# A change to a kernel

A Trainium2 kernel in raw Bass. Each change is traced through the code before it is run; then its result is given, and at the end why.

## The inputs

From the reference program:

~~~python
kernel_name = 'mk_lm_tower_d1_tok_ids768_r4_78b94b'
~~~

The reference program's inputs, by name, type and shape:

~~~text
x: int32 [16, 128]
mask_BS_i1_0: int32 [16, 128]
L0_tok_word_emb: float32 [50257, 192]
L0_tok_pos_emb: float32 [512, 192]
L0_tok_type_emb: float32 [2, 192]
L0_tok_ln_gamma: float32 [192]
L0_tok_ln_beta: float32 [192]
L0_attn_w_qkv: float32 [576, 192]
L0_attn_w_proj: float32 [192, 192]
L0_attn_b_proj: float32 [192]
L0_ffn_Wsc: float32 [192, 4]
L0_ffn_bsc: float32 [4]
L0_ffn_W1c: float32 [4, 192, 768]
L0_ffn_b1c: float32 [4, 768]
L0_ffn_W2c: float32 [4, 768, 192]
L0_ffn_b2c: float32 [4, 192]
L0_ffn_Wsu: float32 [192, 4]
L0_ffn_bsu: float32 [4]
L0_ffn_W1u: float32 [4, 192, 768]
L0_ffn_b1u: float32 [4, 768]
L0_ffn_W2u: float32 [4, 768, 192]
L0_ffn_b2u: float32 [4, 192]
~~~

## The kernel

This version passes the check below. Parts that the changes do not touch are left out, as marked.

~~~python
from contextlib import ExitStack
import concourse.bass as bass
from concourse import mybir
F32 = mybir.dt.float32
F16 = mybir.dt.float16
BF16 = mybir.dt.bfloat16
I32 = mybir.dt.int32
ALU = mybir.AluOpType
ACT = mybir.ActivationFunctionType
AX = mybir.AxisListType.X
ds = bass.ds
P = 128
SEQS = 16
NT = SEQS
N = NT * P
D = 192
D2 = D - P
DX = 2 * P
# ... lines 19 to 22 left out
QC = CH * P
F = 768
FC = F // P
E = 4
CAP = N // E
TC = NT + E - 1
TU = (N - CAP) // P + E - 1
TT = TC + TU
EPS = 1e-5
XS = 2.0 ** 11
QS = 2.0 ** 4
VS = 2.0 ** -3
# ... lines 35 to 55 stand in the diff
        def sem(name):
            return ctx.enter_context(nc.semaphore(name))
        ident = sb("ident", [P, P], F32)
        before = sb("before", [P, P], F16)
        ones = sb("ones", [P, P], F16)
# ... lines 61 to 63 left out
        minus_half = sb("minus_half", [P, 1], F32)
# ... lines 65 to 71 stand in the diff
        pos_sb = sb("pos_sb", [P, D], F32)
# ... lines 73 to 78 left out
        b1_sb = sb("b1_sb", [P, 2 * E, FC], F32)
        b2_sb = sb("b2_sb", [P, 2 * E, D], F32)
        AC = 2 * QC + D + D
        w_hi = sb("w_hi", [P, AC], F16)
        w_lo = sb("w_lo", [P, AC], F16)
# ... lines 84 to 91 stand in the diff
        h = sb("h", [P, 2, D], F32)
# ... lines 93 to 105 left out
        k_lo = sb("k_lo", [P, 2, QC], F16)
        v_sb = sb("v_sb", [P, 2, HEADS, HD + 1], F32)
        rawmax = sb("rawmax", [P, RG, CH], F32)
        negmax = sb("negmax", [P, RG, CH], F32)
# ... lines 110 to 118 stand in the diff
        R2 = NT * 2
# ... lines 120 to 128 left out
        oh = sb("oh", [P, R2, E], F16)
# ... lines 130 to 142 stand in the diff
        tiles_i = sb("tiles_i", [P, E], I32)
        ends = sb("ends", [P, 3, 2 * E], F32)
        ge = sb("ge", [P, TC, E - 1], F32)
        tile_e = sb("tile_e", [P, TC], F32)
# ... lines 147 to 157 left out
        st = stage[:, :, :].rearrange("p a n -> p (a n)")
        oh_s = st[:, 0:N // 2].bitcast(F16).rearrange("p (t s) -> p t s", t=NT)
        at0 = N // 2 + 3 * F
# ... lines 161 to 164 left out
        out_f = sb("out_f", [P, TC], F32)
        experts = sb("experts", [1, TT], I32)
        idx_in = sb("idx_in", [P, TT], I32)
        idx_out = sb("idx_out", [P, TT], I32)
# ... lines 169 to 188 stand in the diff
        s_warm = sem("s_warm")
# ... lines 190 to 208 left out
        s_r = sem("s_r")
# ... lines 210 to 225 stand in the diff
        def has_piece(i):
            return within(i, 4 * E)
# ... lines 228 to 253 stand in the diff
            sp.dma_start(ids_sb[:, :], ids).then_inc(s_ids, 16)
            sp.dma_start(types_sb[:, :], types).then_inc(s_emb, 16)
            sp.dma_start(wide(ty[:, :, :]), type_emb.broadcast_to([P, 2 * D])).then_inc(s_emb, 16)
            sp.dma_start(pos_sb[:, :], pos).then_inc(s_emb, 16)
            sp.dma_start(st[:, 0:AC], wqkvp[0]).then_inc(s_wqkv, 16)
            sp.dma_start(st[:, AC:2 * AC], wqkvp[1]).then_inc(s_wqkv, 16)
            sp.dma_start(gamma_sb[:, :], gamma.broadcast_to([P, D])).then_inc(s_small, 16)
# ... lines 261 to 271 left out
            def body(i, par):
                if has_piece(i + 1) and not (isinstance(i, int) and i < 0):
                    upto(sp, s_esplit, i)
                    load_piece(i + 1, 1 - par)
                if within(i - 2, NT):
                    b = i - 2
                    sp.wait_ge(s_h2, b + 1)
                    upto(sp, s_out0, 16 * b)
                    sp.dma_start(out[ds(b * P, P), :], h2[:, par, :]).then_inc(s_out0, 16)
                    sp.wait_ge(s_xn2, 2 * b + 2)
                    upto(sp, s_x, 16 * b)
# ... lines 283 to 303 stand in the diff
                               base=0, pattern=[[1, P]], channel_multiplier=-1).then_inc(s_const, 1)
            pool.wait_ge(s_const, 3)
            pool.memset(low_rows[P // 2:P, :], XS).then_inc(s_const, 1)
            pool.wait_ge(s_const, 4)
            pool.iota(low_heads_i[:, :], pattern=[[0, 1]], base=0, channel_multiplier=1).then_inc(s_const, 1)
            pool.wait_ge(s_emb, 16 * 3)
            pool.tensor_tensor(pos_sb[:, :], pos_sb[:, :], ty[:, 0, :], ALU.add).then_inc(s_pt, 1)
# ... lines 311 to 362 left out
            steps(pool, body)
            pool.iota(iota_s[:, :], pattern=[[1, P]], base=0, channel_multiplier=0,
                      allow_small_or_imprecise_dtypes=True).then_inc(s_const, 1)
            pool.iota(iota_t[:, :], pattern=[[1, TC]], base=0, channel_multiplier=0,
# ... lines 367 to 399 stand in the diff
            act_e.wait_ge(s_const, 5)
            act_e.activation(w_hi[:, :], st[:, 0:AC], ACT.Copy, scale=XS).then_inc(s_whi, 1)
            act_e.activation(w_tmp[:, :], st[:, AC:2 * AC], ACT.Copy, scale=low_rows[:, :]).then_inc(s_whi, 1)
            act_e.activation(q_low[0:1, 0:1], ident[0:1, 0:1], ACT.Exp).then_inc(s_warm, 1)
            act_e.wait_ge(s_warm, 1)
            act_e.wait_ge(s_dconst, 1)
            def body(i, par):
                def exps(r):
                    if within(i, NT):
                        act_e.wait_ge(s_nmax, 2 * i + r // 2 + 1)
                        upto(act_e, s_PT[r], i)
                        for c in range(CH):
                            ins = act_e.activation(probs[:, r, c, :], bank[:, r, c * P:(c + 1) * P], ACT.Exp,
                                                   bias=negmax[:, r, c:c + 1], scale=SCORE)
                        ins.then_inc(s_P[r], 1)
                def evac_pt(r):
                    if within(i, NT):
                        act_e.wait_ge(s_PT[r], i + 1)
                        upto(act_e, s_O, i)
                        act_e.activation(probs_t[:, r, :, :].rearrange("p c k -> p (c k)"),
                                         bank[:, r, 0:QC], ACT.Copy).then_inc(s_PTe[r], 1)
                if within(i - 4, NT):
                    act_e.wait_ge(s_X2, i - 3)
                    upto(act_e, s_VY, i + 1)
                    act_e.activation(x2t[:, :, :].rearrange("p a t -> p (a t)"), bank[:, X2_BANK, 0:DX],
# ... lines 425 to 437 stand in the diff
                    act_e.wait_ge(s_K, i + 2)
                    act_e.activation(k_hi[:, 1 - par, :], bank[:, T_BANK, 0:QC], ACT.Copy,
                                     scale=UN * QS).then_inc(s_khi, 1)
                exps(2)
                if within(i + 1, NT):
                    act_e.wait_ge(s_Q, i + 2)
                    upto(act_e, s_q, i + 1)
                    act_e.activation(q_low[:, :], bank[:, Q_BANK, 0:QC], ACT.Copy,
                                     scale=low_heads[:, :]).then_inc(s_qlow, 1)
# ... lines 447 to 450 left out
                if within(i + 2, NT + 3):
                    act_e.wait_ge(s_T, i + 3)
                    upto(act_e, s_VY, i + 2)
                    lo, hi = (0 if within(i + 2, NT) else DX), (2 * DX if within(i - 1, NT) else DX)
                    act_e.activation(t_hi[:, lo:hi], bank[:, T_BANK, lo:hi], ACT.Copy, scale=XS).then_inc(s_Thi, 1)
                evac_pt(3)
# ... lines 457 to 496 stand in the diff
            dve.wait_ge(s_const, 5)
# ... lines 498 to 501 left out
            dve.tensor_scalar(low_heads[:, :], low_heads_i[:, :], UN * QS / HD, None, ALU.mult).then_inc(s_dconst, 1)
# ... lines 503 to 515 left out
            def body(i, par):
# ... lines 517 to 578 left out
                if within(i - 2, NT):
# ... lines 580 to 582 left out
                    stt(out=h2[:, par, :], in0=bank[:, V_BANK, D:2 * D], scalar=UN / VS,
                        in1=wide(hb[:, ds((i - 2) % 4, 1), :]), op0=ALU.mult, op1=ALU.add).then_inc(s_h2, 1)
                if within(i - 4, NT):
                    dve.tensor_copy(wide(logits[:, ds(i - 4, 1), :]),
                                    bank[:, V_BANK, QC:QC + 2 * E]).then_inc(s_lg, 1)
                if within(i - 2, NT):
# ... lines 589 to 597 stand in the diff
                    bn_stats(0, we[:, 1 - par, :], s_word, 16 * (j + 2))
                if within(j, NT + 3):
                    dve.wait_ge(s_Thi, i + 3)
                    lo, hi = (0 if within(j, NT) else DX), (2 * DX if within(i - 1, NT) else DX)
                    stt(out=t_lo[:, lo:hi], in0=bank[:, T_BANK, lo:hi], scalar=XS, in1=t_hi[:, lo:hi],
                        op0=ALU.mult, op1=ALU.subtract).then_inc(s_Tlo, 1)
# ... lines 604 to 609 left out
            count = [1]
            def own(*written):
                for ins in written:
                    ins.then_inc(s_r, 1)
                count[0] += len(written)
                dve.wait_ge(s_r, count[0])
# ... lines 616 to 618 left out
            spread = lambda t, n: t.unsqueeze(2).broadcast_to([P, n, E])
            own(dve.tensor_tensor(logits[:, :, :], logits[:, :, :],
                                  br_sb[:, :].unsqueeze(1).broadcast_to([P, NT, 2 * E]), ALU.add))
            dve.tensor_reduce(top[:, :], by_router, AX, ALU.max).then_inc(s_rd, 1)
            dve.wait_ge(s_rd, NT + 1)
            own(dve.tensor_tensor(lg[:, :, :], by_router, spread(top[:, :], R2), ALU.subtract))
            dve.wait_ge(s_ex, 1)
            own(dve.tensor_reduce(den[:, :], ex[:, :, :], AX, ALU.add))
            own(dve.reciprocal(rec[:, :], den[:, :]))
# ... lines 628 to 634 stand in the diff
                dve.tensor_tensor(seen[:, 0, :], eq[:, :, 1], eq[:, :, 0], ALU.max),
                dve.reciprocal(pm_rec[:, :], pmax[:, :]))
            own(dve.tensor_tensor(oh[:, :, 2], eq[:, :, 2], seen[:, 0, :], ALU.is_gt),
                dve.tensor_tensor(seen[:, 1, :], eq[:, :, 2], seen[:, 0, :], ALU.max),
# ... lines 639 to 647 stand in the diff
            def route_in(u):
# ... lines 649 to 659 stand in the diff
                n_t, t0 = (TC, 0) if u == 0 else (TU, TC)
                dve.wait_ge(s_ohx, u + 1)
                own(dve.tensor_reduce(valid[:, :], ohx[:, 0:NT, :], AX, ALU.add))
                own(dve.tensor_tensor(tokv[:, :], token1[:, :], valid[:, :], ALU.mult),
                    dve.tensor_tensor(scv[:, :], scale_r[:, :, u], valid[:, :], ALU.mult))
                dve.wait_ge(s_pre, u + 1)
# ... lines 666 to 680 left out
            def route_one_hots(u):
                n_t = TC if u == 0 else TU
                own(dve.tensor_copy(slot_i[:, :], slot[:, :]))
                own(dve.tensor_scalar(slot_hi[:, :], slot_i[:, :], 7, None, ALU.logical_shift_right),
                    dve.tensor_scalar(slot_lo[:, :], slot_i[:, :], P - 1, None, ALU.bitwise_and))
                own(dve.tensor_copy(slot_hf[:, :], slot_hi[:, :]),
                    dve.tensor_copy(slot_lf[:, :], slot_lo[:, :]))
                own(dve.tensor_tensor(oh_t[:, :, 0:n_t], slot_hf[:, :].unsqueeze(2).broadcast_to([P, NT, n_t]),
                                      iota_t[:, 0:n_t].unsqueeze(1).broadcast_to([P, NT, n_t]), ALU.is_equal),
                    dve.tensor_tensor(oh_s[:, :, :], slot_lf[:, :].unsqueeze(2).broadcast_to([P, NT, P]),
                                      iota_s[:, :].unsqueeze(1).broadcast_to([P, NT, P]), ALU.is_equal))
                for a, value in enumerate((tokv, scv)):
                    ins = dve.tensor_tensor(oh_m[:, :, a, 0:n_t], oh_t[:, :, 0:n_t],
                                            value[:, :].unsqueeze(2).broadcast_to([P, NT, n_t]), ALU.mult)
                ins.then_inc(s_perm, 1)
            def route_out(u):
                n_t, t0 = (TC, 0) if u == 0 else (TU, TC)
                dve.wait_ge(s_inv, u + 1)
                own(dve.tensor_copy(inv[:, :, 0:n_t],
                                    bank[:, 7, 256:256 + 2 * n_t].rearrange("p (a t) -> p a t", a=2)))
                dve.tensor_scalar(idx_in[:, t0:t0 + n_t], inv[:, 0, 0:n_t], -1.0, 0.0, ALU.add,
                                  ALU.max).then_inc(s_route, 1)
                own(dve.tensor_scalar(empty[:, 0:n_t], inv[:, 0, 0:n_t], 0.0, float(2 * N), ALU.is_equal, ALU.mult),
                    dve.tensor_copy(slot_scale[:, t0:t0 + n_t], inv[:, 1, 0:n_t]))
                own(stt(out=out_f[:, 0:n_t], in0=inv[:, 0, 0:n_t], scalar=-1.0, in1=empty[:, 0:n_t],
                        op0=ALU.add, op1=ALU.add))
                dve.tensor_copy(idx_out[:, t0:t0 + n_t], out_f[:, 0:n_t]).then_inc(s_route_out, 1)
            route_in(0)
# ... lines 709 to 753 stand in the diff
            pe.wait_ge(s_wsplit, 2)
            def transposed(b, at, rows):
                pe.transpose(bank[:, b, at:at + P], rows[:, 0:P], ident[:, :])
                return pe.transpose(bank[:, b, at + P:at + DX], rows[:, P:DX], ident[:, :])
            def five(out_ap, terms):
                for n, (lhs, rhs) in enumerate(terms):
                    ins = pe.matmul(out_ap, lhs, rhs, start=(n == 0), stop=(n == 4))
                return ins
            def parts(col, n):
                return w_hi[:, col:col + n], w_lo[:, col:col + n], w_mix[:, col:col + n]
            def body(i, par):
# ... lines 765 to 870 left out
                weighted(2)
# ... lines 872 to 889 stand in the diff
                at = bank[:, 7, 256:256 + 2 * n_t].rearrange("p (a t) -> p a t", a=2)
# ... lines 891 to 953 stand in the diff
    import numpy as np
    import concourse.bacc as bacc
    from concourse import mybir as mb
# ... lines 957 to 973 left out
    wr = np.concatenate([a["L0_ffn_Wsc"], a["L0_ffn_Wsu"]], axis=1)
    laid["wr"] = halves(wr).transpose(1, 0, 2)
    laid["br"] = np.concatenate([a["L0_ffn_bsc"], a["L0_ffn_bsu"]])[None]
    w1 = np.concatenate([a["L0_ffn_W1c"], a["L0_ffn_W1u"]])
# ... lines 978 to 984 left out
    arrays, args = {}, []
    for name in _ORDER:
        arrays[f"in_{name}"] = np.ascontiguousarray(laid[name])
# ... lines 988 to 994 stand in the diff
    return got.reshape(SEQS, P, D)
~~~

## The check

Each version is built for the chip and then run in the instruction-level simulator with its race detector on. The run must end, and the outputs must be finite and agree with the reference within bounds. A version can fail by a data race, a semaphore race, a deadlock, NaN or inf, wrong values, a read of memory that it has not written, or a refusal by the build. The simulator fills memory that was never written with NaN and refuses most reads of bytes that still belong to an earlier tile.

## Change 1, to the kernel above

~~~diff
--- before.py
+++ after.py
@@ -35,21 +35,24 @@
 GS = 2.0 ** 6
 UN = 1.0 / (XS * XS)
 SCORE = HD ** -0.5 / (QS * QS)
-TIE = 2.0 ** -28
-LOWER = 1.0 - 2.0 ** -24
 WE = 2 * F + FC * D
+W1 = 3 * F
+W2 = FC * D
+EW = W1 + 2 * W2
+LEVELS = 7
+STEPS = 15
+AHEAD = 4
+GB = AHEAD + 2
+YB = 3
 def upto(engine, semaphore, count):
     if not isinstance(count, int) or count > 0:
         engine.wait_ge(semaphore, count)
-def stages(first, second, swapped):
-    for stage in ((second, first) if swapped else (first, second)):
-        stage()
 def clip(count, most):
     return min(count, most) if isinstance(count, int) else count
 def within(i, n):
     return not isinstance(i, int) or 0 <= i < n
 def build(nc, ids, types, word, pos, type_emb, gamma, beta, wqkvp, b_proj,
-          wr, br, wexp, b1, b2, xrows, prow_dram, out):
+          wr, br, wexp, b1, b2, xrows, out):
     with ExitStack() as ctx:
         def sb(name, shape, dt):
             return ctx.enter_context(nc.sbuf_tensor(name, shape, dt))
@@ -65,7 +68,7 @@
         iota_s = sb("iota_s", [P, P], F32)
         iota_t = sb("iota_t", [P, TC], F32)
         token1 = sb("token1", [P, NT], F32)
-        tie = sb("tie", [P, P], BF16)
+        iota_m = sb("iota_m", [P, STEPS], F32)
         ids_sb = sb("ids_sb", [P, NT], I32)
         types_sb = sb("types_sb", [P, NT], I32)
         types_f = sb("types_f", [P, NT], F32)
@@ -84,8 +87,8 @@
         w_mix = sb("w_mix", [P, AC], F16)
         w_tmp = sb("w_tmp", [P, AC], F16)
         stage = sb("stage", [P, 2, WE], F32)
-        e_hi = sb("e_hi", [P, 2 * E, WE], F16)
-        e_lo = sb("e_lo", [P, 2 * E, WE], F16)
+        e_w = sb("e_w", [P, 2 * E, EW], F16)
+        w1 = sb("w1", [P, 2, W1], F16)
         piece_cols = ((0, 2 * F), (2 * F, WE))
         we = sb("we", [P, 2, D], F32)
         hg = sb("hg", [P, D], F32)
@@ -110,9 +113,12 @@
         probs = sb("probs", [P, RG, CH, P], F32)
         probs_t = sb("probs_t", [P, RG, CH, P], F32)
         rden = sb("rden", [P, HEADS, 1], F32)
-        HS = F + 4 * DX + 3 * D
-        hs = sb("hs", [P, HS], F32)
-        h2 = hs[:, 0:2 * D].rearrange("p (a d) -> p a d", a=2)
+        h2 = sb("h2", [P, 2, D], F32)
+        xg = sb("xg", [P, GB, DX], F32)
+        xg_hi = sb("xg_hi", [P, 2, DX], F16)
+        xg_lo = sb("xg_lo", [P, 2, DX], F16)
+        yb = sb("yb", [P, D], F32)
+        y = sb("y", [P, YB, D], F32)
         xn2 = sb("xn2", [P, 2, DX], F32)
         x2t = sb("x2t", [P, 2, P], F32)
         logits = sb("logits", [P, NT, 2 * E], F32)
@@ -130,13 +136,16 @@
         pm_rec = sb("pm_rec", [P, R2], F32)
         scale = sb("scale", [P, R2], F32)
         pm_c = sb("pm_c", [P, NT], F32)
-        pmt = sb("pmt", [NT, P], F32)
-        prow = sb("prow", [P, N], F32)
-        crow = sb("crow", [P, N], F32)
-        pml = sb("pml", [NT, P], F32)
-        less = sb("less", [P, 2, N], F16)
-        rank4 = sb("rank4", [P, NT, E], F32)
-        rank = sb("rank", [P, NT], F32)
+        keys = sb("keys", [P, NT, E], F32)
+        cand = sb("cand", [P, 2, E, STEPS], F32)
+        passed = sb("passed", [P, 2, E, STEPS + 1], F32)
+        above = sb("above", [P, 2, NT, E * STEPS], F16)
+        over = sb("over", [P, NT, E], F16)
+        under = sb("under", [P, NT, E], F32)
+        same = sb("same", [P, NT, E], F32)
+        rkx = sb("rkx", [P, NT + 1, E], F16)
+        n_over = sb("n_over", [P, E], F32)
+        late = sb("late", [P, 3, NT, E], F32)
         dropped = sb("dropped", [P, NT], F32)
         ohx = sb("ohx", [P, NT + 1, E], F16)
         tot = sb("tot", [P, E], F32)
@@ -169,20 +178,16 @@
         slot_scale = sb("slot_scale", [P, TT], F32)
         act = st[:, N // 2:N // 2 + 2 * F].rearrange("p (a f) -> p a f", a=2)
         act_hi = st[:, N // 2 + 2 * F:N // 2 + 3 * F].bitcast(F16).rearrange("p (a f) -> p a f", a=2)
-        act_lo = hs[:, 0:F].bitcast(F16).rearrange("p (a f) -> p a f", a=2)
-        xg = hs[:, F:F + 2 * DX].rearrange("p (a d) -> p a d", a=2)
-        xg_hi = hs[:, F + 2 * DX:F + 3 * DX].bitcast(F16).rearrange("p (a d) -> p a d", a=2)
-        xg_lo = hs[:, F + 3 * DX:F + 4 * DX].bitcast(F16).rearrange("p (a d) -> p a d", a=2)
-        yb = hs[:, F + 4 * DX:F + 4 * DX + D]
-        y = hs[:, F + 4 * DX + D:F + 4 * DX + 3 * D].rearrange("p (a d) -> p a d", a=2)
+        at1 = at0 + 2 * NT * TC
+        act_lo = st[:, at1:at1 + F].bitcast(F16).rearrange("p (a f) -> p a f", a=2)
         bank = ctx.enter_context(nc.psum_tensor("bank", [P, 8, 512], F32))
         V_BANK, X2_BANK, T_BANK, Q_BANK = 4, 5, 6, 7
         s_ids, s_emb, s_small, s_wqkv, s_biases, s_b2 = sem("s_ids"), sem("s_emb"), sem("s_small"), sem("s_wqkv"), sem("s_biases"), sem("s_b2")
         s_exp = [sem("s_exp0"), sem("s_exp1")]
         s_word = sem("s_word")
         s_out0, s_x = sem("s_out0"), sem("s_x")
-        s_pm_st, s_pm_ld = [sem("s_pm_st0"), sem("s_pm_st1")], sem("s_pm_ld")
-        s_gather, s_scatter = sem("s_gather"), sem("s_scatter")
+        s_gather = [sem(f"s_gather{n}") for n in range(GB)]
+        s_scatter = [sem(f"s_scatter{n}") for n in range(YB)]
         s_const, s_pconst, s_types, s_pt = sem("s_const"), sem("s_pconst"), sem("s_types"), sem("s_pt")
         s_dconst = sem("s_dconst")
         s_whi, s_wsplit, s_ehi, s_esplit = sem("s_whi"), sem("s_wsplit"), sem("s_ehi"), sem("s_esplit")
@@ -210,16 +215,16 @@
         s_ex = sem("s_ex")
         s_ohx, s_pre, s_perm, s_inv = sem("s_ohx"), sem("s_pre"), sem("s_perm"), sem("s_inv")
         s_route, s_route_out = sem("s_route"), sem("s_route_out")
-        s_pmc, s_pmT, s_pmt, s_pml = sem("s_pmc"), sem("s_pmT"), sem("s_pmt"), sem("s_pml")
-        s_crow, s_lt, s_less, s_cnt = sem("s_crow"), sem("s_lt"), sem("s_less"), sem("s_cnt")
+        s_above, s_cnt = sem("s_above"), sem("s_cnt")
+        s_rkx, s_rank = sem("s_rkx"), sem("s_rank")
+        s_w1 = sem("s_w1")
         s_XT, s_xhi, s_xlo = sem("s_XT"), sem("s_xhi"), sem("s_xlo")
         s_H = [sem("s_H0"), sem("s_H1")]
         s_g = [sem("s_g0"), sem("s_g1")]
         s_ghi, s_glo = sem("s_ghi"), sem("s_glo")
         s_Y, s_yb, s_y = sem("s_Y"), sem("s_yb"), sem("s_y")
-        N_CONST = 8
+        N_CONST = 9
         wide = lambda t: t.rearrange("p t d -> p (t d)")
-        all_hi, all_lo = wide(e_hi[:, :, :]), wide(e_lo[:, :, :])
         def steps(engine, body):
             for i in range(-2, NT + 4):
                 body(i, i % 2)
@@ -228,26 +233,12 @@
         def piece_at(i, par, tensor):
             a, b = piece_cols[par]
             return tensor[:, ds((i - par) * (WE // 2) + a, b - a)]
-        def late(t):
-            return isinstance(t, int) and t in (0, TC - 1, TC)
-        def slot_steps(engine, body, after, looked_up=None):
-            def lookup(first, n):
-                return nc.values_load_multi_w_load_instructions(
-                    experts[0:1, ds(first, n)], engines=[looked_up], min_val=0, max_val=2 * E - 1,
-                    skip_runtime_bounds_check_because="a count of E - 1 comparisons, plus 0 or E")[1]
-            def one(t, **kw):
-                e = (None, None)
-                if looked_up and 0 <= t <= TT:
-                    if t in (0, TC):
-                        engine.wait_ge(s_route, 1 + (t == TC))
-                    first = max(t - 1, 0)
-                    found = lookup(first, min(t, TT - 1) - first + 1)
-                    e = (found[0] if t > 0 else None, found[-1] if t < TT else None)
-                body(t, t % 2, e, **kw)
-            for t in range(-2, TT + 2):
-                one(t, ranks=t < NT)
-                if t in after:
-                    after[t]()
+        def lookup(engine, found, first, n):
+            got = nc.values_load_multi_w_load_instructions(
+                experts[0:1, ds(first, n)], engines=[engine], min_val=0, max_val=2 * E - 1,
+                skip_runtime_bounds_check_because="a count of E - 1 comparisons, plus 0 or E")[1]
+            for m in range(n):
+                found[first + m] = got[m]
         block = ctx.enter_context(nc.Block())
         @block.sync
         def _(sp):
@@ -283,21 +274,13 @@
                     sp.dma_start(xrows[ds(b * P, P), :], xn2[:, par, :]).then_inc(s_x, 16)
             steps(sp, body)
             sp.dma_start(wide(b2_sb[:, :, :]), b2.broadcast_to([P, 2 * E * D])).then_inc(s_b2, 16)
-            for row, (source, ready) in enumerate(((pmt, s_pmt), (pml, s_pml))):
-                sp.wait_ge(ready, 1)
-                sp.dma_start(prow_dram[row].rearrange("(i p) -> i p", p=P), source[:, :]).then_inc(s_pm_st[row], 16)
-            for row, to in enumerate((prow, crow)):
-                sp.wait_ge(s_pm_st[row], 16)
-                sp.dma_start(to[:, :], prow_dram[row:row + 1].broadcast_to([P, N])).then_inc(s_pm_ld, 16)
-            sp.wait_ge(s_pm_ld, 32)
         @block.gpsimd
         def _(pool):
             pool.memset(minus_half[:, :], -0.5).then_inc(s_const, 1)
             pool.memset(ident[:, :], 0.0).then_inc(s_pconst, 1)
             pool.memset(ones[:, :], 1.0).then_inc(s_pconst, 1)
-            pool.memset(tie[:, :], 0.0).then_inc(s_pconst, 1)
             pool.memset(low_rows[:, :], 0.0).then_inc(s_pconst, 1)
-            pool.wait_ge(s_pconst, 4)
+            pool.wait_ge(s_pconst, 3)
             pool.affine_select(out=ident[:, :], in_=ident[:, :], compare_op=ALU.not_equal, fill=1.0,
                                base=0, pattern=[[-1, P]], channel_multiplier=1).then_inc(s_const, 1)
             pool.affine_select(out=before[:, :], in_=ones[:, :], compare_op=ALU.is_gt, fill=0.0,
@@ -367,33 +350,38 @@
                       allow_small_or_imprecise_dtypes=True).then_inc(s_const, 1)
             pool.iota(token1[:, :], pattern=[[P, NT]], base=1, channel_multiplier=1,
                       allow_small_or_imprecise_dtypes=True).then_inc(s_const, 1)
-            pool.affine_select(out=tie[:, :], in_=tie[:, :], compare_op=ALU.is_ge, fill=TIE,
-                               base=0, pattern=[[-1, P]], channel_multiplier=1).then_inc(s_dconst, 1)
+            pool.iota(iota_m[:, :], pattern=[[1, STEPS]], base=1, channel_multiplier=0,
+                      allow_small_or_imprecise_dtypes=True).then_inc(s_const, 1)
             pool.wait_ge(s_x, 16 * NT)
             pool.wait_ge(s_word, 16 * NT)
             pool.wait_ge(s_out0, 16 * NT)
-            def tiles(t, par, e, ranks=False):
-                g = t + 2
-                if within(g, TT):
-                    if isinstance(g, int) and g in (0, TC):
-                        pool.wait_ge(s_route, 1 + (g == TC))
-                    upto(pool, s_gather, 16 * g)
-                    upto(pool, s_XT, g - 1)
-                    pool.indirect_dma_start(
-                        out=xg[:, par, :], out_offset=None, in_=xrows,
-                        in_offset=bass.IndirectOffsetOnAxis(ap=idx_in[:, g:g + 1], axis=0)).then_inc(s_gather, 16)
-                o = t - 2
-                if within(o, TT):
-                    if isinstance(o, int) and o in (0, TC):
-                        pool.wait_ge(s_route_out, 1 + (o == TC))
-                    upto(pool, s_scatter, 16 * o)
-                    pool.wait_ge(s_y, o + 1)
-                    pool.indirect_dma_start(
-                        out=out, out_offset=bass.IndirectOffsetOnAxis(ap=idx_out[:, o:o + 1], axis=0),
-                        in_=y[:, par, :], in_offset=None, bounds_check=N - 1, oob_is_err=False,
-                        compute_op=ALU.add).then_inc(s_scatter, 16)
-            slot_steps(pool, tiles, {})
-            pool.wait_ge(s_scatter, 16 * TT)
+            def gather(g):
+                if g in (0, TC):
+                    pool.wait_ge(s_route, 1 + (g == TC))
+                upto(pool, s_XT, g - GB + 1)
+                pool.indirect_dma_start(
+                    out=xg[:, g % GB, :], out_offset=None, in_=xrows,
+                    in_offset=bass.IndirectOffsetOnAxis(ap=idx_in[:, g:g + 1], axis=0)).then_inc(s_gather[g % GB], 16)
+            def scatter(o):
+                if o in (0, TC):
+                    pool.wait_ge(s_route_out, 1 + (o == TC))
+                if o == TC:
+                    for n in range(YB):
+                        pool.wait_ge(s_scatter[n], 16 * len(range(n, TC, YB)))
+                pool.wait_ge(s_y, o + 1)
+                pool.indirect_dma_start(
+                    out=out, out_offset=bass.IndirectOffsetOnAxis(ap=idx_out[:, o:o + 1], axis=0),
+                    in_=y[:, o % YB, :], in_offset=None, bounds_check=N - 1, oob_is_err=False,
+                    compute_op=ALU.add).then_inc(s_scatter[o % YB], 16)
+            for g in range(AHEAD):
+                gather(g)
+            for t in range(TT + 2):
+                if t + AHEAD < TT:
+                    gather(t + AHEAD)
+                if t >= 2:
+                    scatter(t - 2)
+            for n in range(YB):
+                pool.wait_ge(s_scatter[n], 16 * len(range(n, TT, YB)))
         @block.scalar
         def _(act_e):
             act_e.wait_ge(s_wqkv, 32)
@@ -425,13 +413,15 @@
                                      ACT.Copy).then_inc(s_x2t, 1)
                 if has_piece(i):
                     act_e.wait_ge(s_exp[par], 8 * (i - par) + 16)
-                    to, (a, b) = piece_at(i, par, all_hi), piece_cols[par]
+                    x, (a, b) = i // 2, piece_cols[par]
                     if par == 0:
-                        act_e.activation(to[:, 0:F], stage[:, 1, 0:F], ACT.Copy, scale=XS)
-                        act_e.activation(to[:, F:2 * F], stage[:, 1, F:2 * F], ACT.Copy,
+                        act_e.activation(e_w[:, x, 0:F], stage[:, 1, 0:F], ACT.Copy, scale=XS)
+                        act_e.activation(e_w[:, x, W1:W1 + F], stage[:, 1, F:2 * F], ACT.Copy,
                                          scale=low_rows[:, :]).then_inc(s_ehi, 1)
                     else:
-                        act_e.activation(to, stage[:, 1, a:b], ACT.Copy, scale=XS).then_inc(s_ehi, 1)
+                        act_e.wait_ge(s_esplit, i)
+                        act_e.activation(e_w[:, x, W1:W1 + W2], stage[:, 1, a:b], ACT.Copy,
+                                         scale=XS).then_inc(s_ehi, 1)
                 exps(0)
                 exps(1)
                 if within(i + 1, NT):
@@ -457,40 +447,38 @@
             steps(act_e, body)
             act_e.wait_ge(s_r, 3)
             act_e.activation(ex[:, :, :], lg[:, :, :], ACT.Exp).then_inc(s_ex, 1)
-            act_e.wait_ge(s_pmT, 1)
-            act_e.activation(pmt[:, :], bank[0:NT, 2, 0:P], ACT.Copy).then_inc(s_pmt, 1)
             act_e.activation(q_low[0:1, 0:1], ident[0:1, 0:1], ACT.Gelu).then_inc(s_warm, 1)
             act_e.wait_ge(s_warm, 2)
-            def tiles(t, par, e, ranks=False):
-                def next_rows():
-                    if within(t + 1, TT):
-                        act_e.wait_ge(s_XT, t + 2)
-                        upto(act_e, s_H[1], t)
-                        act_e.activation(xg_hi[:, 1 - par, :], bank[:, 4, 0:DX], ACT.Copy, scale=XS).then_inc(s_xhi, 1)
-                def this_tile():
-                    if within(t - 2, TT):
-                        o = t - 2
-                        if isinstance(o, int) and o in (0, TC):
-                            act_e.wait_ge(s_route_out, 1 + (o == TC))
-                        act_e.wait_ge(s_yb, o + 1)
-                        upto(act_e, s_scatter, 16 * (o - 1))
-                        act_e.activation(y[:, par, :], yb[:, :], ACT.Copy, scale=slot_scale[:, ds(o, 1)]).then_inc(s_y, 1)
-                    if within(t, TT):
-                        upto(act_e, s_glo, t - 1)
-                        for half in range(2):
-                            act_e.wait_ge(s_H[half], t + 1)
-                            for f in range(half * 3, half * 3 + 3):
-                                ins = act_e.activation(
-                                    act[:, par, f * P:(f + 1) * P],
-                                    bank[:, 2 * par + half, (f % 3) * P:(f % 3 + 1) * P],
-                                    ACT.Gelu, bias=b1_sb[:, ds(e[1], 1), f:f + 1].rearrange("p a b -> p (a b)"),
-                                    scale=UN)
-                            ins.then_inc(s_g[half], 1)
-                        act_e.wait_ge(s_g[1], t + 1)
-                        upto(act_e, s_Y, t - 1)
-                        act_e.activation(act_hi[:, par, :], act[:, par, :], ACT.Copy, scale=GS).then_inc(s_ghi, 1)
-                stages(next_rows, this_tile, late(t))
-            slot_steps(act_e, tiles, {}, mybir.EngineType.Activation)
+            def rows_hi(t):
+                act_e.wait_ge(s_XT, t + 1)
+                upto(act_e, s_H[1], t - 1)
+                act_e.activation(xg_hi[:, t % 2, :], bank[:, 4, 0:DX], ACT.Copy,
+                                 scale=XS).then_inc(s_xhi, 1)
+            found = {}
+            act_e.wait_ge(s_route, 1)
+            lookup(mybir.EngineType.Activation, found, 0, 2)
+            rows_hi(0)
+            for t in range(TT):
+                par = t % 2
+                if t + 1 == TC - 1:
+                    act_e.wait_ge(s_route, 2)
+                if t + 2 < TT:
+                    lookup(mybir.EngineType.Activation, found, t + 2, 1)
+                if t + 1 < TT:
+                    rows_hi(t + 1)
+                upto(act_e, s_glo, t - 1)
+                for half in range(2):
+                    act_e.wait_ge(s_H[half], t + 1)
+                    for f in range(half * 3, half * 3 + 3):
+                        ins = act_e.activation(
+                            act[:, par, f * P:(f + 1) * P],
+                            bank[:, 2 * par + half, (f % 3) * P:(f % 3 + 1) * P],
+                            ACT.Gelu, bias=b1_sb[:, ds(found[t], 1), f:f + 1].rearrange("p a b -> p (a b)"),
+                            scale=UN)
+                    ins.then_inc(s_g[half], 1)
+                act_e.wait_ge(s_g[1], t + 1)
+                upto(act_e, s_Y, t - 1)
+                act_e.activation(act_hi[:, par, :], act[:, par, :], ACT.Copy, scale=GS).then_inc(s_ghi, 1)
         @block.vector
         def _(dve):
             stt = dve.scalar_tensor_tensor
@@ -589,9 +577,15 @@
                     bn_stats(2, h2[:, par, :], s_h2, i - 1)
                 if has_piece(i):
                     dve.wait_ge(s_ehi, i + 1)
-                    a, b = piece_cols[par]
-                    stt(out=piece_at(i, par, all_lo), in0=stage[:, 1, a:b], scalar=XS,
-                        in1=piece_at(i, par, all_hi), op0=ALU.mult, op1=ALU.subtract).then_inc(s_esplit, 1)
+                    x, (a, b) = i // 2, piece_cols[par]
+                    if par == 0:
+                        high = e_w[:, x, 0:2 * W1].rearrange("p (n f) -> p n f", n=2)[:, :, 0:F]
+                        stt(out=e_w[:, x, F:W1].rearrange("p (n f) -> p n f", n=2),
+                            in0=stage[:, 1, 0:2 * F].rearrange("p (n f) -> p n f", n=2), scalar=XS, in1=high,
+                            op0=ALU.mult, op1=ALU.subtract).then_inc(s_esplit, 1)
+                    else:
+                        stt(out=e_w[:, x, W1 + W2:EW], in0=stage[:, 1, a:b], scalar=XS, in1=e_w[:, x, W1:W1 + W2],
+                            op0=ALU.mult, op1=ALU.subtract).then_inc(s_esplit, 1)
                 if within(i - 2, NT):
                     bn_aggr(2, i - 1, s_xn2, 2 * (i - 2))
                 if within(j + 1, NT):
@@ -628,7 +622,6 @@
             own(dve.tensor_tensor(pr[:, :, :], ex[:, :, :], spread(rec[:, :], R2), ALU.mult))
             own(dve.tensor_reduce(pmax[:, :], pr[:, :, :], AX, ALU.max))
             common = pmax[:, :].rearrange("p (i r) -> p i r", r=2)[:, :, 0]
-            dve.tensor_copy(pm_c[:, :], common).then_inc(s_pmc, 1)
             own(dve.tensor_tensor(eq[:, :, :], pr[:, :, :], spread(pmax[:, :], R2), ALU.is_equal))
             own(dve.tensor_copy(oh[:, :, 0], eq[:, :, 0]),
                 dve.tensor_tensor(oh[:, :, 1], eq[:, :, 1], eq[:, :, 0], ALU.is_gt),
@@ -639,9 +632,8 @@
                 dve.tensor_tensor(scale[:, :], pmax[:, :], pm_rec[:, :], ALU.mult))
             own(dve.tensor_tensor(oh[:, :, 3], eq[:, :, 3], seen[:, 1, :], ALU.is_gt),
                 dve.memset(ohx[:, NT, :], 0.0),
+                dve.memset(passed[:, 0, :, STEPS], 0.0),
                 dve.memset(ends[:, :, 0:E], 0.0))
-            dve.wait_ge(s_pmt, 1)
-            dve.tensor_scalar(pml[:, :], pmt[:, :], LOWER, None, ALU.mult).then_inc(s_pml, 1)
             dve.wait_ge(s_const, N_CONST)
             oh_r = oh[:, :, :].rearrange("p (i r) e -> p i r e", r=2)
             scale_r = scale[:, :].rearrange("p (i r) -> p i r", r=2)
@@ -649,11 +641,12 @@
                 if u == 0:
                     dve.tensor_copy(ohx[:, 0:NT, :], oh_r[:, :, 0, :]).then_inc(s_ohx, 1)
                     return
-                dve.wait_ge(s_cnt, NT)
-                own(dve.tensor_tensor(rank4[:, :, :], bank[:, 6, 0:NT * E].rearrange("p (i e) -> p i e", e=E),
-                                      oh_r[:, :, 0, :], ALU.mult))
-                own(dve.tensor_reduce(rank[:, :], rank4[:, :, :], AX, ALU.add))
-                own(dve.tensor_scalar(dropped[:, :], rank[:, :], float(CAP), None, ALU.is_ge))
+                dve.wait_ge(s_rank, 1)
+                own(stt(out=late[:, 0, :, :], in0=bank[:, 7, 0:NT * E].rearrange("p (i e) -> p i e", e=E),
+                        scalar=float(CAP), in1=rkx[:, 0:NT, :], op0=ALU.is_ge, op1=ALU.mult),
+                    dve.tensor_tensor(late[:, 1, :, :], under[:, :, :], oh_r[:, :, 0, :], ALU.mult))
+                own(dve.tensor_tensor(late[:, 2, :, :], late[:, 0, :, :], late[:, 1, :, :], ALU.add))
+                own(dve.tensor_reduce(dropped[:, :], late[:, 2, :, :], AX, ALU.add))
                 dve.tensor_tensor(ohx[:, 0:NT, :], oh_r[:, :, 1, :], spread(dropped[:, :], NT),
                                   ALU.mult).then_inc(s_ohx, 1)
             def route_tiles(u):
@@ -709,45 +702,83 @@
             route_tiles(0)
             route_one_hots(0)
             route_out(0)
-            def tiles(t, par, e, ranks=False):
-                def next_rows():
-                    if within(t + 1, TT):
-                        dve.wait_ge(s_xhi, t + 2)
-                        stt(out=xg_lo[:, 1 - par, :], in0=bank[:, 4, 0:DX], scalar=XS, in1=xg_hi[:, 1 - par, :],
-                            op0=ALU.mult, op1=ALU.subtract).then_inc(s_xlo, 1)
-                def this_tile():
-                    if ranks and within(t, NT):
-                        if isinstance(t, int) and t == 0:
-                            dve.wait_ge(s_pm_ld, 32)
-                            dve.wait_ge(s_dconst, 2)
-                        block = ds(t * P, P)
-                        upto(dve, s_lt, t)
-                        dve.tensor_copy(crow[:, block], prow[:, block]).then_inc(s_crow, 1)
-                        upto(dve, s_cnt, t - 1)
-                        dve.wait_ge(s_crow, t + 1)
-                        dve.tensor_scalar(less[:, par, :], crow[:, :], pm_c[:, ds(t, 1)], None,
-                                          ALU.is_lt).then_inc(s_lt, 1)
-                        dve.wait_ge(s_lt, t + 1)
-                        stt(out=less[:, par, block], in0=prow[:, block], scalar=pm_c[:, ds(t, 1)],
-                            in1=tie[:, :], op0=ALU.subtract, op1=ALU.is_lt).then_inc(s_less, 1)
-                    if within(t - 1, TT):
-                        o = t - 1
-                        dve.wait_ge(s_Y, o + 1)
-                        upto(dve, s_y, o)
-                        stt(out=yb[:, :], in0=bank[:, 5, 0:D], scalar=1.0 / (XS * GS),
-                            in1=wide(b2_sb[:, ds(e[0], 1), :]), op0=ALU.mult, op1=ALU.add).then_inc(s_yb, 1)
-                    if within(t, TT):
-                        dve.wait_ge(s_ghi, t + 1)
-                        upto(dve, s_Y, t - 1)
-                        stt(out=act_lo[:, par, :], in0=act[:, par, :], scalar=GS, in1=act_hi[:, par, :],
-                            op0=ALU.mult, op1=ALU.subtract).then_inc(s_glo, 1)
-                stages(next_rows, this_tile, late(t))
-            def second_in():
-                route_in(1)
-                route_tiles(1)
+            def thresholds(level):
+                now, old = level % 2, (level - 1) % 2
+                if level > 0:
+                    dve.wait_ge(s_cnt, level)
+                    own(stt(out=passed[:, old, :, 0:STEPS],
+                            in0=bank[:, 6, 0:E * STEPS].rearrange("p (e m) -> p e m", e=E), scalar=float(CAP),
+                            in1=cand[:, old, :, :], op0=ALU.is_ge, op1=ALU.mult))
+                    own(dve.tensor_reduce(passed[:, now, :, STEPS], passed[:, old, :, :], AX, ALU.max))
+                if level < LEVELS:
+                    own(stt(out=cand[:, now, :, :], in0=iota_m[:, :].unsqueeze(1).broadcast_to([P, E, STEPS]),
+                            scalar=2.0 ** (-3 - 4 * level),
+                            in1=passed[:, now, :, STEPS:].broadcast_to([P, E, STEPS]), op0=ALU.mult, op1=ALU.add))
+                    dve.tensor_tensor(above[:, now, :, :].rearrange("p i (e m) -> p i e m", e=E),
+                                      keys[:, :, :].unsqueeze(3).broadcast_to([P, NT, E, STEPS]),
+                                      cand[:, now, :, :].unsqueeze(1).broadcast_to([P, NT, E, STEPS]),
+                                      ALU.is_ge).then_inc(s_above, 1)
+            def ranks_in():
+                limit = passed[:, LEVELS % 2, :, STEPS].unsqueeze(1).broadcast_to([P, NT, E])
+                own(dve.tensor_tensor(over[:, :, :], keys[:, :, :], limit, ALU.is_gt),
+                    dve.tensor_tensor(same[:, :, :], keys[:, :, :], limit, ALU.is_equal),
+                    dve.tensor_tensor(under[:, :, :], keys[:, :, :], limit, ALU.is_lt))
+                own(dve.tensor_reduce(n_over[:, :], over[:, :, :].rearrange("p i e -> p e i"), AX, ALU.add))
+                own(dve.tensor_copy(rkx[:, NT, :], n_over[:, :]))
+                dve.tensor_tensor(rkx[:, 0:NT, :], same[:, :, :], oh_r[:, :, 0, :], ALU.mult).then_inc(s_rkx, 1)
+            def copy_w1(t):
+                upto(dve, s_H[1], t - 1)
+                dve.tensor_copy(w1[:, t % 2, :], wide(e_w[:, ds(found[t], 1), 0:W1])).then_inc(s_w1, 1)
+            def rows_lo(t):
+                dve.wait_ge(s_xhi, t + 1)
+                stt(out=xg_lo[:, t % 2, :], in0=bank[:, 4, 0:DX], scalar=XS,
+                    in1=xg_hi[:, t % 2, :], op0=ALU.mult, op1=ALU.subtract).then_inc(s_xlo, 1)
+            def rows_out(o):
+                if o == TC:
+                    dve.wait_ge(s_route_out, 2)
+                dve.wait_ge(s_Y, o + 1)
+                upto(dve, s_y, o)
+                stt(out=yb[:, :], in0=bank[:, 5, 0:D], scalar=1.0 / (XS * GS),
+                    in1=wide(b2_sb[:, ds(found[o], 1), :]), op0=ALU.mult, op1=ALU.add).then_inc(s_yb, 1)
+                if o >= YB:
+                    dve.wait_ge(s_scatter[o % YB], 16 * (o // YB))
+                dve.wait_ge(s_yb, o + 1)
+                dve.tensor_scalar(y[:, o % YB, :], yb[:, :], slot_scale[:, o:o + 1], None, ALU.mult).then_inc(s_y, 1)
             dve.wait_ge(s_b2, 16)
-            slot_steps(dve, tiles, {NT - 1: second_in, NT: lambda: route_one_hots(1), NT + 1: lambda: route_out(1)},
-                       mybir.EngineType.DVE)
+            found = {}
+            dve.wait_ge(s_route, 1)
+            lookup(mybir.EngineType.DVE, found, 0, 2)
+            copy_w1(0)
+            own(dve.tensor_tensor(keys[:, :, :], oh_r[:, :, 0, :], spread(common, NT), ALU.mult))
+            rows_lo(0)
+            for t in range(TT + 2):
+                if t + 2 < TT:
+                    if t + 2 == TC:
+                        dve.wait_ge(s_route, 2)
+                    lookup(mybir.EngineType.DVE, found, t + 2, 1)
+                if 0 <= t - 2:
+                    rows_out(t - 2)
+                if 0 <= t - 1 < TT:
+                    o = t - 1
+                    dve.wait_ge(s_ghi, o + 1)
+                    upto(dve, s_Y, o - 1)
+                    stt(out=act_lo[:, o % 2, :], in0=act[:, o % 2, :], scalar=GS, in1=act_hi[:, o % 2, :],
+                        op0=ALU.mult, op1=ALU.subtract).then_inc(s_glo, 1)
+                if t + 1 < TT:
+                    rows_lo(t + 1)
+                    copy_w1(t + 1)
+                if t <= LEVELS:
+                    thresholds(t)
+                if t == LEVELS:
+                    ranks_in()
+                if t == LEVELS + 1:
+                    route_in(1)
+                if t == LEVELS + 2:
+                    route_tiles(1)
+                if t == LEVELS + 3:
+                    route_one_hots(1)
+                if t == LEVELS + 4:
+                    route_out(1)
         @block.tensor
         def _(pe):
             pe.wait_ge(s_const, 5)
@@ -872,18 +903,15 @@
                 weighted(3)
             pe.wait_ge(s_biases, 16 * 3)
             steps(pe, body)
-            pe.wait_ge(s_pmc, 1)
-            pe.transpose(bank[0:NT, 2, 0:P], pm_c[:, :], ident[:, :]).then_inc(s_pmT, 1)
-            def counts(u):
-                pe.wait_ge(s_ohx, u + 1)
+            def counts(of, done):
                 at = bank[:, 7, 0:(NT + 1) * E]
-                pe.matmul(at, before[:, :], ohx[:, :, :].rearrange("p i e -> p (i e)"), start=True, stop=False)
+                pe.matmul(at, before[:, :], of[:, :, :].rearrange("p i e -> p (i e)"), start=True, stop=False)
                 for n in range(NT):
                     pe.matmul(bank[:, 7, (n + 1) * E:(NT + 1) * E], ones[:, :],
-                              ohx[:, n:n + 1, :].broadcast_to([P, NT - n, E]), start=False, stop=False,
+                              of[:, n:n + 1, :].broadcast_to([P, NT - n, E]), start=False, stop=False,
                               skip_group_check=True)
-                ins = pe.matmul(at, ones[:, :], ohx[:, NT:, :].broadcast_to([P, NT + 1, E]), start=False, stop=True)
-                ins.then_inc(s_pre, 1)
+                ins = pe.matmul(at, ones[:, :], of[:, NT:, :].broadcast_to([P, NT + 1, E]), start=False, stop=True)
+                ins.then_inc(done, 1)
             def invert(u):
                 n_t = TC if u == 0 else TU
                 pe.wait_ge(s_perm, u + 1)
@@ -891,63 +919,66 @@
                 for n in range(NT):
                     ins = pe.matmul(at, oh_s[:, n, :], oh_m[:, n, :, 0:n_t], start=(n == 0), stop=(n == NT - 1))
                 ins.then_inc(s_inv, 1)
-            counts(0)
+            pe.wait_ge(s_ohx, 1)
+            counts(ohx, s_pre)
             invert(0)
             pe.wait_ge(s_esplit, 4 * E)
             pe.wait_ge(s_route, 1)
-            pe.wait_ge(s_pmt, 1)
-            def tiles(t, par, e, ranks=False):
-                def next_rows():
-                    if within(t + 1, TT):
-                        pe.wait_ge(s_gather, 16 * (t + 2))
-                        upto(pe, s_xlo, t + 1)
-                        ins = transposed(4, 0, xg[:, 1 - par, :])
-                        ins.then_inc(s_XT, 1)
-                def this_tile():
-                    if within(t, TT):
-                        x0h, x1h = xg_hi[:, par, 0:P], xg_hi[:, par, P:DX]
-                        x0l, x1l = xg_lo[:, par, 0:P], xg_lo[:, par, P:DX]
-                        pe.wait_ge(s_xlo, t + 1)
-                        for half in range(2):
-                            upto(pe, s_g[half], t - 1)
-                            for f in range(3 * half, 3 * half + 3):
-                                def w(src, part, f=f):
-                                    return wide(src[:, ds(e[1], 1), part * F + f * P:part * F + (f + 1) * P])
-                                ins = five(bank[:, 2 * par + half, (f % 3) * P:(f % 3 + 1) * P],
-                                           ((w(e_hi, 0), x0h), (w(e_lo, 0), x0h), (w(e_hi, 0), x0l),
-                                            (w(e_lo, 1), x1h), (w(e_lo, 1), x1l)))
-                            ins.then_inc(s_H[half], 1)
-                    if ranks and within(t - 1, NT):
-                        b = t - 1
-                        first = isinstance(b, int) and b == 0
-                        pe.wait_ge(s_less, b + 1)
-                        for n in range(NT):
-                            ins = pe.matmul(bank[:, 6, n * E:(n + 1) * E], less[:, 1 - par, n * P:(n + 1) * P],
-                                            wide(oh[:, ds(2 * b, 1), :]), start=(first and n == 0), stop=False,
-                                            skip_group_check=True)
-                        ins.then_inc(s_cnt, 1)
-                    if within(t - 1, TT):
-                        o = t - 1
-                        pe.wait_ge(s_glo, o + 1)
-                        upto(pe, s_yb, o)
-                        for c in range(FC):
-                            ah, al = act_hi[:, 1 - par, c * P:(c + 1) * P], act_lo[:, 1 - par, c * P:(c + 1) * P]
-                            cols = slice(2 * F + c * D, 2 * F + (c + 1) * D)
-                            wh, wl = wide(e_hi[:, ds(e[0], 1), cols]), wide(e_lo[:, ds(e[0], 1), cols])
-                            pe.matmul(bank[:, 5, 0:D], ah, wh, start=(c == 0), stop=False)
-                            pe.matmul(bank[:, 5, 0:D], ah, wl, start=False, stop=False)
-                            ins = pe.matmul(bank[:, 5, 0:D], al, wh, start=False, stop=(c == FC - 1))
-                        ins.then_inc(s_Y, 1)
-                stages(next_rows, this_tile, late(t))
-            def last_rank():
-                b = NT - 1
-                pe.wait_ge(s_less, b + 1)
-                for n in range(NT):
-                    ins = pe.matmul(bank[:, 6, n * E:(n + 1) * E], less[:, b % 2, n * P:(n + 1) * P],
-                                    oh[:, 2 * b, :], start=False, stop=True, skip_group_check=True)
-                ins.then_inc(s_cnt, 1)
-                counts(1)
-            slot_steps(pe, tiles, {NT - 1: last_rank, NT + 1: lambda: invert(1)}, mybir.EngineType.PE)
+            def rows_t(t):
+                pe.wait_ge(s_gather[t % GB], 16 * (t // GB + 1))
+                upto(pe, s_xlo, t)
+                ins = transposed(4, 0, xg[:, t % GB, :])
+                ins.then_inc(s_XT, 1)
+            found = {}
+            lookup(mybir.EngineType.PE, found, 0, 2)
+            rows_t(0)
+            for t in range(TT + 1):
+                par = t % 2
+                if t + 2 < TT:
+                    if t + 2 == TC:
+                        pe.wait_ge(s_route, 2)
+                    lookup(mybir.EngineType.PE, found, t + 2, 1)
+                if t + 1 < TT:
+                    rows_t(t + 1)
+                if t < TT:
+                    x0h, x1h = xg_hi[:, par, 0:P], xg_hi[:, par, P:DX]
+                    x0l, x1l = xg_lo[:, par, 0:P], xg_lo[:, par, P:DX]
+                    pe.wait_ge(s_xlo, t + 1)
+                    pe.wait_ge(s_w1, t + 1)
+                    for half in range(2):
+                        upto(pe, s_g[half], t - 1)
+                        for f in range(3 * half, 3 * half + 3):
+                            hi, lo, mix = (w1[:, par, n * F + f * P:n * F + (f + 1) * P] for n in range(3))
+                            ins = five(bank[:, 2 * par + half, (f % 3) * P:(f % 3 + 1) * P],
+                                       ((hi, x0h), (lo, x0h), (hi, x0l), (mix, x1h), (mix, x1l)))
+                        ins.then_inc(s_H[half], 1)
+                if t < LEVELS:
+                    pe.wait_ge(s_above, t + 1)
+                    for n in range(NT):
+                        ins = pe.matmul(bank[:, 6, 0:E * STEPS], ones[:, :], above[:, t % 2, n, :],
+                                        start=(n == 0), stop=(n == NT - 1))
+                    ins.then_inc(s_cnt, 1)
+                if t == LEVELS:
+                    pe.wait_ge(s_rkx, 1)
+                    counts(rkx, s_rank)
+                if t == LEVELS + 1:
+                    pe.wait_ge(s_ohx, 2)
+                    counts(ohx, s_pre)
+                if t == LEVELS + 3:
+                    invert(1)
+                if 0 <= t - 1:
+                    o = t - 1
+                    pe.wait_ge(s_glo, o + 1)
+                    upto(pe, s_yb, o)
+                    to = bank[:, 5, 0:D]
+                    for c in range(FC):
+                        ah, al = act_hi[:, 1 - par, c * P:(c + 1) * P], act_lo[:, 1 - par, c * P:(c + 1) * P]
+                        wh, wl = (wide(e_w[:, ds(found[o], 1), W1 + n * W2 + c * D:W1 + n * W2 + (c + 1) * D])
+                                  for n in range(2))
+                        pe.matmul(to, ah, wh, start=(c == 0), stop=False)
+                        pe.matmul(to, ah, wl, start=False, stop=False)
+                        ins = pe.matmul(to, al, wh, start=False, stop=(c == FC - 1))
+                    ins.then_inc(s_Y, 1)
 _ORDER = ["ids", "types", "word", "pos", "type_emb", "gamma", "beta", "wqkvp", "b_proj", "wr", "br",
           "wexp", "b1", "b2"]
 def kernel(**inputs):
@@ -988,7 +1019,6 @@
         args.append(nc.dram_tensor(f"in_{name}", laid[name].shape, mb.dt.from_np(laid[name].dtype),
                                    kind="ExternalInput").ap())
     args.append(nc.dram_tensor("xrows", (N, DX), mb.dt.float32).ap())
-    args.append(nc.dram_tensor("prow_dram", (2, N), mb.dt.float32).ap())
     out = nc.dram_tensor("out_0", (N, D), mb.dt.float32, kind="ExternalOutput").ap()
     build(nc, *args, out)
     got = run(nc, [arrays], core_ids=[0]).results[0]["out_0"]
~~~

### Trace

1. Hunks in order.
- Constants: `W1`=2304, `W2`=1152, `EW`=4608, `LEVELS`=7, `STEPS`=15, `AHEAD`=4, `GB`=6, `YB`=3; `stages` and `prow_dram` go.
- SBUF: `tie`→`iota_m`; `e_hi`/`e_lo`→`e_w`, `w1`; `hs` becomes separate `h2`, `xg`, `xg_hi`, `xg_lo`, `yb`, `y`; the rank rows become `keys`, `cand`, `passed`, `above`, `over`, `under`, `same`, `rkx`, `n_over`, `late`; `act_lo` moves into `stage` at `at1`.
- Semaphores: `s_gather` ×6, `s_scatter` ×3, `s_above`, `s_rkx`, `s_rank`, `s_w1`; the `s_pm*` family, `s_crow`, `s_lt`, `s_less` go; `N_CONST` is 9.
- SP loses the rank-row DMAs. Pool gets run-ahead gathers and scatters. ACT, DVE and PE get rewritten tile loops, a threshold search in bank 6, ranks in bank 7, H in banks 0-3, rows in bank 4, Y in bank 5.

2. Space. Weights: 86016 bytes before, 73728+9216=82944 now. `hs` was 9472; its replacements are 1536+6144+1024+1024+768+2304=12800. `prow`, `crow` and `less` alone free 24576 against about 6700 for the search buffers. The total shrinks.

3. Constants. Pool increments `s_const` for minus_half, ident, before, low_rows, low_heads_i, iota_s, iota_t, token1, iota_m: nine, matching `N_CONST`. `s_pconst` counts ident, ones, low_rows: three. The `s_dconst` 2 wait disappears with `tie`. Nothing printed waits for a removed semaphore.

4. Weight layout. For par 0, ACT writes columns 0:768 and 2304:3072. `high` views 0:4608 as two rows of 2304 and takes the first 768 of each: those same columns. The output 768:2304 receives lo, then mix. For par 1, ACT overwrites 2304:3456; would it destroy the temporary too early? `act_e.wait_ge(s_esplit, i)` waits for split i-1, the reader. lo goes to 3456:4608. Does that wait deadlock? DVE's split i-1 waits for `s_ehi` i, given by ACT one step earlier. DVE lines 517 to 578 before it are left out; the printed lines show no need for a later ACT step.

5. `copy_w1` reads 0:2304 of any expert. The last write there is piece 14's; ACT's piece 15 waits `s_esplit` 15, and DVE's piece 15 waits `s_ehi` 16, so DVE is behind both writers. PE reads the W2 part after `pe.wait_ge(s_esplit, 4 * E)`.

6. `act_lo` sits at 3328+608=3936 to 4704, within 5376 words. Do `oh_t` and `oh_m` end below 3936? Lines 161 to 164 are left out. With `oh_t` in 4-byte and `oh_m` in 2-byte elements they need 304+304=608 words, just the 608 reserved. Piece 15 of `stage` is read before any of this on DVE, and PE's `s_esplit` 16 wait precedes ACT's `act_hi`.

7. Threshold search. Level 0 candidates are m/8 up to 1.875; level 1 steps 2^-7; level 6 steps 2^-27. Keys are 0 or at least 0.25, so fp32 spacing is at least 2^-25 and the rounded last candidates cover every representable value in the interval. The limit is the 512th largest key, or 0 if the expert has fewer.
Buffers: `passed[:, 0, :, STEPS]` is memset; level 1 fills row 0 and reduces into row 1; level 7 has now=1, old=0, and `limit` reads `LEVELS % 2`=1. `above[now]` reuse at level t follows `s_cnt` t, which covers level t-2's PE read. Each bank 6 read is owned before the next `s_above`.

8. Ranks. `rkx[:, NT]` holds per-partition counts over the limit; the last `counts` matmul sums it into every column, and the others add earlier equal keys. (rank>=512)*same plus under*oh marks the dropped tokens. With limit 0, `same*oh` and `under` are empty. The STT has one PSUM input and one SBUF input; the Trainium skill's PSUM page permits one PSUM tensor input. Outputs are F32 sums, or F16 zeros, ones and counts up to 16, exact.

9. Bank 7: `counts(rkx)` waits `s_rkx`, behind `route_out(0)`'s owned read. `counts(ohx)` waits `s_ohx` 2, behind the owned rank read. `invert(1)` waits `s_perm` 2, and `route_out(1)` waits `s_inv` 2. `first_mm` clears the whole bank's bits, but these groups run one after another.

10. Tile pipeline, t=0. `rows_t(0)`→`rows_hi(0)`→`copy_w1(0)`, `rows_lo(0)`. PE `rows_t(1)` needs `s_xlo` 1; then H(0) needs `s_w1` 1; then `s_above` 1, given after DVE's `rows_lo(1)`, which needs `s_xhi` 2, which needs `s_XT` 2, already issued before. No cycle. t=2: DVE `rows_out(0)` needs `s_Y` 1 from PE t=1; PE's Y(1) needs `s_yb` 1 and `s_glo` 2, both DVE t=2. t=7: DVE needs `s_cnt` 7 (PE t=6), then `ranks_in` frees PE. t=8: `s_rank`, `s_ohx` 2, `s_pre` 2. t=10: `s_perm` 2, `s_inv` 2. t=11: `s_route` 2, well before t=17 asks for it. The last trips, PE t=34 Y(33) and DVE t=35 `rows_out(33)`, match.

11. Buffer reuse. `w1` slot t%2 waits `s_H[1]` t-1, the reader t-2. `xg_hi` has the same wait; `xg_lo` follows through `s_xhi`. `act` waits `s_glo` t-1; `act_hi` and `act_lo` wait `s_Y`. H banks wait `s_g[half]` t-1. `yb` waits `s_y` o. Bank 4 is read by DVE only after ACT's `s_xhi`, and rewritten after `s_xlo`.

12. Gathers: slot g%6 waits `s_XT` g-5, so tile g-6 was transposed; PE waits 16*(t//6+1) on that slot's own semaphore, never two in flight. Trip g=19 waits `s_route` 2 at Pool t=15, given at DVE t=11.

13. Scatters: is `s_scatter[o % 3]` shared by two in flight? `y(o)` waits 16*(o//3), so scatter o-3 has landed before `s_y` releases scatter o. Scatters o and o+1 now overlap, each reading and adding into `out`. The Trainium skill warns that an accumulate beside another access of the same bytes loses writes. Within pass 0 each token takes one slot, and empty slots become 2N-1 or more, beyond `bounds_check`, so rows are disjoint. At o=19 Pool waits for all 19 (7, 6 and 6 per semaphore), separating passes. Only a detector that takes the whole `out` as written would object; that is not visible here.

14. Lookups: `found` values are used at most two trips later, and loads of columns 0 to 18 are disjoint from pass 1's columns. DVE, ACT and PE all wait `s_route` 2 before column 19.

15. No failure is established. The riskiest access is the overlapping accumulate into `out`, closed by unique rows per pass and the `if o == TC` waits. The remaining doubt is the hidden `oh_m` layout and how finely the detector views `out`. The forecast is a pass.

Verdict before the run: it passes the check (chance of passing: 78 in 100).

### Result

The version passed the check. It also gave the right result on a Trainium2 chip.

## Why change 1 passed

A near version failed with a data race:

~~~text
PsumBankConflict: PSUM bank conflict (core 0): PE WRITE(bank) and the earlier Activation READ(bank) both use PSUM bank 4, partitions 0-31, and nothing orders them: the earlier instruction is Activation instruction #353 and engine PE is only synchronized with Activation instructions through #351.
Prior Instruction I-1816 : ACT Activation wait:S[s_XT]>=1 out=[dt.float16@xg_hi_set:[[512, 128], [1, 256]]] in=[dt.float32@bank_set+2048:[[4096, 128], [1, 256]], 0, 2048, 0] func=ActivationFunctionType.Copy  update:S[s_xhi]++1
[cut]
~~~

From that version to this one:

~~~diff
--- before.py
+++ after.py
@@ -453,5 +453,5 @@
                 act_e.wait_ge(s_XT, t + 1)
                 upto(act_e, s_H[1], t - 1)
-                act_e.activation(xg_hi[:, t % 2, :], bank[:, 4, (t % 2) * DX:(t % 2 + 1) * DX], ACT.Copy,
+                act_e.activation(xg_hi[:, t % 2, :], bank[:, 4, 0:DX], ACT.Copy,
                                  scale=XS).then_inc(s_xhi, 1)
             found = {}
@@ -732,5 +732,5 @@
             def rows_lo(t):
                 dve.wait_ge(s_xhi, t + 1)
-                stt(out=xg_lo[:, t % 2, :], in0=bank[:, 4, (t % 2) * DX:(t % 2 + 1) * DX], scalar=XS,
+                stt(out=xg_lo[:, t % 2, :], in0=bank[:, 4, 0:DX], scalar=XS,
                     in1=xg_hi[:, t % 2, :], op0=ALU.mult, op1=ALU.subtract).then_inc(s_xlo, 1)
             def rows_out(o):
@@ -739,5 +739,5 @@
                 dve.wait_ge(s_Y, o + 1)
                 upto(dve, s_y, o)
-                stt(out=yb[:, :], in0=bank[:, 5, (o % 2) * DX:(o % 2) * DX + D], scalar=1.0 / (XS * GS),
+                stt(out=yb[:, :], in0=bank[:, 5, 0:D], scalar=1.0 / (XS * GS),
                     in1=wide(b2_sb[:, ds(found[o], 1), :]), op0=ALU.mult, op1=ALU.add).then_inc(s_yb, 1)
                 if o >= YB:
@@ -927,6 +927,6 @@
             def rows_t(t):
                 pe.wait_ge(s_gather[t % GB], 16 * (t // GB + 1))
-                upto(pe, s_xlo, t - 1)
-                ins = transposed(4, (t % 2) * DX, xg[:, t % GB, :])
+                upto(pe, s_xlo, t)
+                ins = transposed(4, 0, xg[:, t % GB, :])
                 ins.then_inc(s_XT, 1)
             found = {}
@@ -970,6 +970,6 @@
                     o = t - 1
                     pe.wait_ge(s_glo, o + 1)
-                    upto(pe, s_yb, o - 1)
-                    to = bank[:, 5, (o % 2) * DX:(o % 2) * DX + D]
+                    upto(pe, s_yb, o)
+                    to = bank[:, 5, 0:D]
                     for c in range(FC):
                         ah, al = act_hi[:, 1 - par, c * P:(c + 1) * P], act_lo[:, 1 - par, c * P:(c + 1) * P]
~~~

The weak place is PSUM bank 4. PE writes each tile's transposed rows there, ACT reads them for `xg_hi`, then DVE reads them for `xg_lo`. Here `upto(pe, s_xlo, t)` stands before `transposed(4, 0, ...)`. `s_xlo` reaches t only after `rows_lo(t-1)`, which waited `s_xhi` t, so both earlier reads of bank 4 are over before the next transpose writes it.

The near version put alternate tiles in the two halves of bank 4 and waited only `upto(pe, s_xlo, t - 1)`. For t=1 that is count 0, so no wait at all. The message names the ACT read that waits `S[s_XT]>=1` at offset 2048, which is tile 0 at bank 4, column 0. The PE write is likely tile 1's transpose at column 256; the message gives it no instruction id. The columns are disjoint but the bank is the same.

The rule is in the message ("both use PSUM bank 4 ... nothing orders them"). The Trainium skill's PSUM page agrees: two engines on one bank and quadrant collide even at disjoint columns, so guard by bank, not address. By that page the near version would be at risk on a chip too (not run). This version's pass was also seen on the chip.

The trace in hindsight. The forecast was right. Step 11 decided it: bank 4 is "rewritten after `s_xlo`", and DVE reads it only after ACT's `s_xhi`. Step 15 ranked the overlapping scatters riskier, while the near version broke at bank 4.

Step 14 is false: "used at most two trips later". DVE loads `found[o]` at trip o-2 and `rows_out(o)` uses it at trip o+2, four trips later; PE's Y(o) uses it at trip o+1, three later. Only ACT uses it two later.

Step 6 rested on left-out lines for `oh_t` and `oh_m`, and step 4 on lines 517 to 578. Step 13's doubt, a detector taking the whole `out` as written, is settled for the simulator: it raised no race.

To carry over. When a change splits one PSUM bank between tiles by columns, check that the writer still waits for the other engines' last reads anywhere in that bank and quadrant, since disjoint columns do not separate them.
